# A change to a kernel

A Trainium2 kernel in Tile for eight cores. Each change is traced through the code before it is run; then its result is given, and at the end why.

## The inputs

From the reference program:

~~~python
kernel_name = 'mk_flamingo_gated_d1_seqx_r4_ed6da2'
~~~

The reference program's inputs, by name, type and shape, before any split over the cores:

~~~text
x: bfloat16 [8, 512, 512]
ctx_2048: bfloat16 [8, 1601, 512]
g_xattn: bfloat16 [1]
g_ffn: bfloat16 [1]
L0_xattn_wq: bfloat16 [512, 512]
L0_xattn_bq: bfloat16 [512]
L0_xattn_wkv: bfloat16 [1024, 512]
L0_xattn_bkv: bfloat16 [1024]
L0_xattn_wp: bfloat16 [512, 512]
L0_xattn_bp: bfloat16 [512]
L0_ffn_gate_w: bfloat16 [32, 512]
L0_ffn_gate_bias: bfloat16 [32]
L0_ffn_w1: bfloat16 [32, 512, 256]
L0_ffn_w2: bfloat16 [32, 256, 512]
L0_ffn_w3: bfloat16 [32, 512, 256]
L0_ffn_shared_gate: bfloat16 [512, 512]
L0_ffn_shared_up: bfloat16 [512, 512]
L0_ffn_shared_down: bfloat16 [512, 512]
~~~

## The kernel

This version passes the check below. Parts that the changes do not touch are left out, as marked.

~~~python
import numpy as np
import concourse.bass as bass
import concourse.tile as tile
from concourse import mybir
BF = mybir.dt.bfloat16
F16 = mybir.dt.float16
F32 = mybir.dt.float32
I32 = mybir.dt.int32
U32 = mybir.dt.uint32
ALU = mybir.AluOpType
ACTF = mybir.ActivationFunctionType
AX = mybir.AxisListType
PSUM = bass.MemoryType.PSUM
GROUPS = [list(range(8))]
MAGIC = 12582912.0
M = 1601
MT = 13
LAST = M - 12 * 128
# ... lines 19 to 24 stand in the diff
    return {
        "x": (ALLAX, None, None),
        "ctx_2048": (ALLAX, None, None),
        "L0_ffn_w1": (ALLAX, None, None),
        "L0_ffn_w2": (ALLAX, None, None),
        "L0_ffn_w3": (ALLAX, None, None),
    }
def mrows(i):
    return 128 if i < 12 else LAST
def kernel(tc, ins, outs):
# ... lines 35 to 41 stand in the diff
    wk_cm = tc.tile_pool(name="wk", bufs=2)
    wk = wk_cm.__enter__()
    sm_cm = tc.tile_pool(name="sm", bufs=4)
    sm = sm_cm.__enter__()
    att_cm = tc.tile_pool(name="att", bufs=1)
    att = att_cm.__enter__()
    ap_cm = tc.tile_pool(name="ap", bufs=2, reuse_waits="tile")
    ap = ap_cm.__enter__()
    hd_cm = tc.tile_pool(name="hd", bufs=1)
    hd = hd_cm.__enter__()
# ... lines 52 to 65 left out
    A.dma_start(out=wq[:, 0, :], in_=wqin[:, 0, :])
# ... lines 67 to 76 left out
    with nc.allow_non_contiguous_dma(reason="bias columns"):
        A.dma_start(out=bqc[:], in_=ins["L0_xattn_bq"][:].rearrange("(t p) -> p t", p=128))
    with nc.allow_non_contiguous_dma(reason="last row"):
        SY.dma_start(out=ctxT[:, :, 1600:1601], in_=cin[1600:1601, :].rearrange("o (k p) -> p k o", p=128))
    bvb = cst.tile([128, 512], BF, name="bvb")
    SY.dma_start(out=bvb[:], in_=ins["L0_xattn_bkv"][512:1024].unsqueeze(0).to_broadcast([128, 512]))
    SY.dma_start(out=gg[:, 0:1], in_=ins["g_xattn"][:].unsqueeze(0).to_broadcast([128, 1]))
    SY.dma_start(out=gg[:, 1:2], in_=ins["g_ffn"][:].unsqueeze(0).to_broadcast([128, 1]))
    bpb = cst.tile([128, 512], BF, name="bpb")
    SY.dma_start(out=bpb[:], in_=ins["L0_xattn_bp"][:].unsqueeze(0).to_broadcast([128, 512]))
    gbb = cst.tile([128, 32], BF, name="gbb")
    SY.dma_start(out=gbb[:], in_=ins["L0_ffn_gate_bias"][:].unsqueeze(0).to_broadcast([128, 32]))
# ... lines 89 to 95 left out
    A.activation(warm[:], nshift[:], ACTF.Exp)
    magic = cst.tile([128, 1], F32, name="magic")
    V.memset(magic[:], MAGIC)
    Di = cst.tile([128, 128], I32, name="Di")
    G.iota(Di[:], pattern=[[1, 128]], base=0, channel_multiplier=-1)
    mhalf = cst.tile([128, 1], F32, name="mhalf")
    G.memset(mhalf[:], -0.5)
# ... lines 103 to 105 left out
    V.tensor_single_scalar(ident[:], D[:], 0.0, op=ALU.is_equal)
    ident32 = cst.tile([128, 128], F32, name="ident32")
    V.tensor_copy(ident32[:], ident[:])
    ones32 = cst.tile([128, 128], F32, name="ones32")
    G.memset(ones32[:], 1.0)
    tri = cst.tile([128, 128], BF, name="tri")
    ones = cst.tile([128, 128], BF, name="ones")
    it32i = cst.tile([128, 32], I32, name="it32i")
    G.iota(it32i[:], pattern=[[1, 32]], base=0, channel_multiplier=0)
    it32 = cst.tile([128, 32], F32, name="it32")
    rowi = cst.tile([128, 1], I32, name="rowi")
    G.iota(rowi[:], pattern=[[0, 1]], base=0, channel_multiplier=1)
    rowf = cst.tile([128, 1], F32, name="rowf")
    zt = cst.tile([128, RW], BF, name="zt")
    dup = cst.tile([128, 2, 2, 2, 32], F32, name="dup")
    for pp_ in range(2):
        V.tensor_copy(dup[:, pp_], ident32[:, 64 * pp_:64 * pp_ + 64].rearrange("x (a d) -> x a d", d=32).unsqueeze(2).to_broadcast([128, 2, 2, 32]))
    lowi = cst.tile([128, 1], I32, name="lowi")
# ... lines 124 to 129 left out
    tg = cst.tile([128, 2], F32, name="tg")
    tgfh = cst.tile([128, 1], F32, name="tgfh")
    dloc = nc.dram_tensor("dloc", [32 * 128, RW], BF)
# ... lines 133 to 148 left out
    def run(*gens):
        gens = list(gens)
        while gens:
            for gn in list(gens):
                try:
                    next(gn)
                except StopIteration:
                    gens.remove(gn)
    def g_stats(src, tagp, res):
        st = sm.tile([128, 6], F32, name="st", tag="st" + tagp)
        V.bn_stats(st[:], src)
        yield
        mv = sm.tile([128, 2], F32, name="mv", tag="mv" + tagp)
        V.bn_aggr(mv[:], st[:])
        yield
        ve = sm.tile([128, 1], F32, name="ve", tag="ve" + tagp)
        V.tensor_single_scalar(ve[:], mv[:, 1:2], 1e-5, op=ALU.add)
        rstd = sm.tile([128, 1], F32, name="rstd", tag="rs" + tagp)
        G.tensor_tensor(out=rstd[:], in0=ve[:], in1=mhalf[:], op=ALU.pow)
        yield
        res["ln"] = (mv, rstd)
    def layer_stats(src, tagp):
        r = {}
        run(g_stats(src, tagp, r))
        return r["ln"]
    def round_clamp(src, inv, dst, eng):
        r1 = wk.tile([128, 512], F32, name="r1", tag="r1")
        if eng is A:
            A.activation(r1[:], src, ACTF.Identity, scale=inv, bias=magic[:])
        else:
            eng.tensor_scalar(out=r1[:], in0=src, scalar1=inv, scalar2=MAGIC, op0=ALU.mult, op1=ALU.add)
        V.tensor_scalar(out=dst, in0=r1[:], scalar1=-MAGIC, scalar2=127.0, op0=ALU.add, op1=ALU.min)
    def g_quant(src, tagp, res):
        am = sm.tile([128, 1], F32, name="am", tag="am" + tagp)
        V.tensor_reduce(out=am[:], in_=src, axis=AX.X, op=ALU.max, apply_absolute_value=True)
        yield
        V.tensor_single_scalar(am[:], am[:], 127.0 * 1e-8, op=ALU.max)
        yield
        inv = sm.tile([128, 1], F32, name="inv", tag="inv" + tagp)
        V.reciprocal(inv[:], am[:])
        yield
        V.tensor_single_scalar(inv[:], inv[:], 127.0, op=ALU.mult)
        s = sm.tile([128, 1], F32, name="s", tag="s" + tagp)
        V.tensor_single_scalar(s[:], am[:], 1.0 / 127.0, op=ALU.mult)
        yield
        res["q"] = (s, inv)
    def quant_scale(src, tagp):
        r = {}
        run(g_quant(src, tagp, r))
        return r["q"]
    def weight_scale(wt, o0, o1, s, inv, tagp):
        n = o1 - o0
        am = sm.tile([128, n], F32, name="am", tag="wam" + tagp, bufs=1)
        for o in range(o0, o1):
            V.tensor_reduce(out=am[:, o - o0:o - o0 + 1], in_=wt[:, o, :], axis=AX.X, op=ALU.max, apply_absolute_value=True)
            yield
        sh = sm.tile([128, n], BF, name="wsh", tag="wsh" + tagp, bufs=1)
        lo = sm.tile([128, n], F32, name="wlo", tag="wlo" + tagp, bufs=1)
        r = sm.tile([128, n], F32, name="wr", tag="wr" + tagp, bufs=1)
        V.tensor_single_scalar(s, am[:], 1.0 / 127.0, op=ALU.mult)
        yield
        for it in range(2):
            V.tensor_copy(sh[:], s)
            yield
            V.tensor_tensor(out=lo[:], in0=s, in1=sh[:], op=ALU.subtract)
            yield
            V.scalar_tensor_tensor(out=r[:], in0=sh[:], scalar=-127.0, in1=am[:], op0=ALU.mult, op1=ALU.add)
            yield
            V.scalar_tensor_tensor(out=r[:], in0=lo[:], scalar=-127.0, in1=r[:], op0=ALU.mult, op1=ALU.add)
            yield
            if it == 0:
                V.scalar_tensor_tensor(out=s, in0=r[:], scalar=1.0 / 127.0, in1=s, op0=ALU.mult, op1=ALU.add)
                yield
        V.tensor_single_scalar(am[:], am[:], 127.0 * 1e-8, op=ALU.max)
        yield
        V.tensor_single_scalar(s, s, 1e-8, op=ALU.max)
        yield
        f = sm.tile([128, n], F32, name="wf", tag="wf" + tagp, bufs=1)
        V.scalar_tensor_tensor(out=f[:], in0=am[:], scalar=-(2.0 ** -25), in1=r[:], op0=ALU.mult, op1=ALU.is_gt)
        yield
        V.tensor_single_scalar(r[:], r[:], 0.0, op=ALU.not_equal)
        yield
        V.scalar_tensor_tensor(out=f[:], in0=f[:], scalar=-2.0, in1=r[:], op0=ALU.mult, op1=ALU.add)
        yield
        V.tensor_scalar(out=f[:], in0=f[:], scalar1=2.0 ** -21, scalar2=1.0, op0=ALU.mult, op1=ALU.add)
        yield
        V.reciprocal(inv, am[:])
        yield
        V.scalar_tensor_tensor(out=inv, in0=inv, scalar=127.0, in1=f[:], op0=ALU.mult, op1=ALU.mult)
        yield
    q2 = att.tile([128, 8, 512], F16, name="q2")
    KT2 = att.tile([128, 8, MT * 128], F16, name="KT2", tag="KT2")
    Va = att.tile([128, MT, 16, 33], F16, name="Va", tag="Va")
    xqT = att.tile([128, 4, 512], BF, name="xqT", tag="xqT")
    sxb = att.tile([128, 512], F32, name="sxb")
    wpT = cst.tile([128, 4, 512], BF, name="wpT")
    swp = cst.tile([128, 512], F32, name="swp")
    gwT = cst.tile([128, 4, 32], F32, name="gwT")
# ... lines 247 to 251 left out
    osb = [None] * 4
    base = cst.tile([128, 4, 512], F32, name="base")
    selb = cst.tile([128, 4, 32], BF, name="selb")
    ps_cm = tc.tile_pool(name="ps", bufs=2, space=PSUM)
    ps = ps_cm.__enter__()
    pS_cm = tc.tile_pool(name="pS", bufs=2, space=PSUM)
    pS = pS_cm.__enter__()
    pA_cm = tc.tile_pool(name="pA", bufs=2, space=PSUM)
    pA = pA_cm.__enter__()
    def transpose4(src_fn, dst, rows=128, eng=None, clamp=False):
        pt = ps.tile([128, 4, 128], src_fn(0).dtype, name="pt", tag="m")
        for k in range(4):
            T.transpose(pt[:, k, :rows], src_fn(k), ident[:rows, :rows])
        if clamp:
            V.tensor_single_scalar(dst, pt[:, :, :rows], -127.0, op=ALU.max)
        elif eng is A:
            A.copy(dst, pt[:, :, :rows])
        else:
            V.tensor_copy(dst, pt[:, :, :rows])
    def bcast_row(s, dst, scalar=None):
        sdg = sm.tile([128, 128], F32, name="sdiag", tag="sdiag", bufs=2)
        V.tensor_single_scalar(sdg[:], ident32[:], s, op=ALU.mult)
        psx = ps.tile([128, 128], F32, name="psx", tag="m")
        T.matmul(psx[:], ones32[:], sdg[:], start=True, stop=True)
        if scalar is None:
            V.tensor_copy(dst, psx[:])
        else:
            V.tensor_single_scalar(dst, psx[:], scalar, op=ALU.mult)
    pre = {}
    def wq_pre(o0, o1, eng):
        yield from weight_scale(wq, o0, o1, swq[:, o0:o1, 0], invq[:, o0:o1], "q%d" % o0)
        for o in range(o0, o1):
            wqd = wk.tile([128, 512], BF, name="wqd", tag="wqd%d" % o, bufs=1)
            round_clamp(wq[:, o, :], invq[:, o:o + 1], wqd[:], eng)
# ... lines 286 to 291 stand in the diff
            T.transpose(pt[:, k, :], wqd[:, k * 128:(k + 1) * 128], ident[:])
        V.tensor_single_scalar(wqT[:, :, o * 128:(o + 1) * 128], pt[:], -127.0, op=ALU.max)
        if o:
            return
        dup_cols(wq0[:], wqT[:, :, 0:128])
        pd = ps.tile([128, 2, 2], F32, name="pd", tag="m")
        for pr in range(2):
            T.matmul(pd[:, pr, :], dup[:, pr].rearrange("x a r d -> x (a r d)"), swq[:, o, :], start=True, stop=True)
        V.tensor_copy(sb2[:, 2 * o:2 * o + 2, :], pd[:])
    def wp_pre():
        yield from weight_scale(wp, 0, 4, swpc[:], invp[:], "p")
        for o in range(4):
            wpd = wk.tile([128, 512], BF, name="wpd", tag="wqd%d" % o, bufs=1)
            round_clamp(wp[:, o, :], invp[:, o:o + 1], wpd[:], G)
# ... lines 306 to 311 stand in the diff
    def x_pre(t, eng):
        r = {}
        yield from g_stats(xs[:, t, :], "x", r)
        mv, rstd = r["ln"]
        xn = wk.tile([128, 512], F32, name="xn", tag="xn")
        V.tensor_scalar(out=xn[:], in0=xs[:, t, :], scalar1=mv[:, 0:1], scalar2=rstd[:], op0=ALU.subtract, op1=ALU.mult)
        yield
        yield from g_quant(xn[:], "x", r)
        s, inv = r["q"]
        xq = wk.tile([128, 512], BF, name="xq", tag="xq", bufs=3)
# ... lines 322 to 327 stand in the diff
    def dup_cols(dst, src):
        dv = dst.rearrange("p k (h r d) -> p k h r d", r=2, d=32)
        for r in range(2):
            V.tensor_copy(dv[:, :, :, r, :], src.rearrange("p k (h d) -> p k h d", d=32))
    def q_dup(pr, t0, t1):
        n = (t1 - t0) * 128
        pq = ps.tile([128, 512], F32, name="pq", tag="m")
        for k in range(4):
            T.matmul(pq[:, :n], wq0[:, k, pr * 128:(pr + 1) * 128], xqT[:, k, t0 * 128:t1 * 128], start=(k == 0), stop=(k == 3))
        qf = wk.tile([128, 512], F32, name="qf", tag="xn")
        V.scalar_tensor_tensor(out=qf[:, :n], in0=pq[:, :n], scalar=sb2[:, pr, 0:1], in1=sxb[:, t0 * 128:t1 * 128], op0=ALU.mult, op1=ALU.mult)
        qh = wk.tile([128, 512], F16, name="qh", tag="qh")
        V.tensor_single_scalar(qh[:, :n], qf[:, :n], sb2[:, pr, 1:2], op=ALU.add)
        V.scalar_tensor_tensor(out=qf[:, :n], in0=qh[:, :n], scalar=nlow[:], in1=qf[:, :n], op0=ALU.mult, op1=ALU.add)
        V.tensor_single_scalar(q2[:, pr, t0 * 128:t1 * 128], qf[:, :n], sb2[:, pr, 1:2], op=ALU.add)
    def q_proj(g, t0, t1):
        n = (t1 - t0) * 128
        pq = ps.tile([128, 512], F32, name="pq", tag="m")
        for k in range(4):
            T.matmul(pq[:, :n], wqT[:, k, g * 128:(g + 1) * 128], xqT[:, k, t0 * 128:t1 * 128], start=(k == 0), stop=(k == 3))
        qf = wk.tile([128, 512], F32, name="qf", tag="xn")
        V.scalar_tensor_tensor(out=qf[:, :n], in0=pq[:, :n], scalar=swq[:, g, 0:1], in1=sxb[:, t0 * 128:t1 * 128], op0=ALU.mult, op1=ALU.mult)
        qh = wk.tile([128, 2, 512], F16, name="qh", tag="qh2")
        V.tensor_single_scalar(qh[:, 0, :n], qf[:, :n], swq[:, g, 1:2], op=ALU.add)
        V.scalar_tensor_tensor(out=qh[:, 1, :n], in0=qf[:, :n], scalar=swq[:, g, 1:2], in1=qh[:, 0, :n], op0=ALU.add, op1=ALU.subtract)
        for h in range(4):
            for r in range(2):
                p0 = 64 * (h % 2) + 32 * r
                SY.dma_start(out=q2[p0:p0 + 32, 2 * g + h // 2, t0 * 128:t1 * 128], in_=qh[32 * h:32 * h + 32, r, :n])
    def k_dup(pr, c):
        n = 512 if c < 3 else LAST
        pk = ps.tile([128, 512], F32, name="pk", tag="m")
        for k in range(4):
            T.matmul(pk[:, :n], wk0[:, k, pr * 128:(pr + 1) * 128], ctxT[:, k, c * 512:c * 512 + n], start=(k == 0), stop=(k == 3))
        V.tensor_copy(KT2[:, pr, c * 512:c * 512 + n], pk[:, :n])
    ktg = {}
    def k_proj(g, c):
        n = 512 if c < 3 else LAST
        if c == 0:
            ktg[g] = att.tile([128, MT * 128], F16, name="KTg", tag="KTg", bufs=1)
        pk = ps.tile([128, 512], F32, name="pk", tag="m")
        for k in range(4):
            T.matmul(pk[:, :n], wkvT[:, k, g * 128:(g + 1) * 128], ctxT[:, k, c * 512:c * 512 + n], start=(k == 0), stop=(k == 3))
        V.tensor_copy(ktg[g][:, c * 512:c * 512 + n], pk[:, :n])
# ... lines 372 to 376 left out
    def v_proj(g, c):
        mts = list(range(c * 4, min(c * 4 + 4, MT)))
        r = 128 if c < 3 else LAST
        pv = ps.tile([128, 4, 128], F32, name="pv", tag="m")
        for j, i in enumerate(mts):
            for k in range(4):
                T.matmul(pv[:r, j, :], ctxT[:, k, i * 128:i * 128 + r], wkvT[:, k, 512 + g * 128:512 + (g + 1) * 128], start=(k == 0), stop=(k == 3))
        n = len(mts)
        (A.copy if g == 0 else V.tensor_copy)(Va[:r, c * 4:c * 4 + n, g * 4:g * 4 + 4, 0:32], pv[:r, 0:n, :].rearrange("p j (h d) -> p j h d", d=32))
    SCALE = 1.0 / float(np.sqrt(32.0))
    side = []
    done = set()
    def add(tag, fn, *args):
        side.append((tag, fn, args))
    def pop():
        if side:
            tag, fn, args = side.pop(0)
            fn(*args)
            done.add(tag)
    def need(*tags):
        for tag in tags:
            while tag not in done:
                assert side, tag
                pop()
    def base_prep():
        tbp = wk.tile([128, 512], F32, name="tbp", tag="xn")
        V.tensor_single_scalar(tbp[:], bpb[:], tg[:, 0:1], op=ALU.mult)
        for t in range(4):
            V.tensor_tensor(out=base[:, t, :], in0=xs[:, t, :], in1=tbp[:], op=ALU.add)
    mw = {}
    def gw_prep():
        transpose4(lambda k: gw[:, k * 128:(k + 1) * 128], gwT[:], rows=32)
    def expert_weights():
        hd_cm.__exit__(None, None, None)
        mw["cm"] = tc.tile_pool(name="mw", bufs=1)
        pool = mw["cm"].__enter__()
# ... lines 413 to 420 left out
    def ffn_weights():
        sh["sg"] = att.tile([128, 4, 512], BF, name="sg", tag="xqT")
        sh["su"] = att.tile([128, 4, 512], BF, name="su", tag="wqT")
        sh["sd"] = cst.tile([128, 4, 512], BF, name="sd")
        for n in ("sg", "su", "sd"):
            SY.dma_start(out=sh[n][:], in_=ins["L0_ffn_shared_" + {"sg": "gate", "su": "up", "sd": "down"}[n]].rearrange("(t p) c -> p t c", p=128))
    sh = {}
    def run_(fn, *a):
        run(fn(*a))
    pt = ps.tile([128, 4, 128], BF, name="pt", tag="m")
    for k in range(4):
        T.transpose(pt[:, k, :], wkv[:, k * 128:(k + 1) * 128], ident[:])
    wd = wk0[:].rearrange("p k (h r d) -> p k h r d", r=2, d=32)
    for r in range(2):
        A.copy(wd[:, :, :, r, :], pt[:].rearrange("p k (h d) -> p k h d", d=32))
    for i in range(4):
        transpose4(lambda k: ctx[:, i, k * 128:(k + 1) * 128], ctxT[:, :, i * 128:(i + 1) * 128], eng=A)
    run(x_pre(0, A), wq_pre(0, 1, A))
    G.memset(Va[:, :, :, 32:33], 1.0)
    x_prep(0)
    wq_prep(0)
    k_dup(0, 0)
# ... lines 443 to 462 stand in the diff
        add("", k_proj, g, 0)
        add("", k_proj, g, 1)
        add("", wq_prep, g)
        add("", k_proj, g, 2)
        add("kd%d" % g, k_proj, g, 3)
        add("q%d0" % g, q_proj, g, 0, 4)
        for c in range(4):
# ... lines 470 to 476 stand in the diff
        add("wp%d" % o, wp_prep, o)
    add("ffnw", ffn_weights)
    add("mw", expert_weights)
    add("late", late_consts)
    def qtag(g, qt):
        if g == 0:
            return "q01" if qt else None
        return "q%d0" % g
    units = []
    for g, qt in ((0, 0), (0, 1), (0, 2), (0, 3), (1, 0), (1, 1), (2, 0), (2, 1), (3, 0), (3, 1), (1, 2), (2, 2), (3, 2), (1, 3), (2, 3), (3, 3)):
        for c in range(4):
            for pair in range(2):
                units.append((g, qt, c, pair))
    avs = {}
    avn = {}
    live = {}
    def unit_S(u):
        g, qt, c, pair = u
        if c == 0 and pair == 0 and qtag(g, qt):
            need(qtag(g, qt))
        if g or c:
            need("kd%d" % g if g else "k0%d" % c)
        mts = list(range(c * 4, min(c * 4 + 4, MT)))
        r = 128 if c < 3 else LAST
        S = pS.tile([128, 2, 512], F32, name="S", tag="S")
        for j, mi in enumerate(mts):
            for a in range(2):
                T.matmul(S[:r, a, j * 128:(j + 1) * 128], KT2[64 * a:64 * a + 64, 2 * g + pair, mi * 128:mi * 128 + r],
                         q2[64 * a:64 * a + 64, 2 * g + pair, qt * 128:(qt + 1) * 128], start=True, stop=True, skip_group_check=True)
        live[u] = S
    def unit_exp(u):
        g, qt, c, pair = u
# ... lines 509 to 511 left out
        P = ap.tile([128, 2, 512], F16, name="P", tag="P", bufs=NP)
        A.activation(P[:r, :, :n], S[:r, :, :n], ACTF.Exp, scale=SCALE, bias=nshift[:r, :])
        live[u] = P
    def unit_AV(u):
        g, qt, c, pair = u
        need("v%d%d" % (g, c))
        mts = list(range(c * 4, min(c * 4 + 4, MT)))
        r = 128 if c < 3 else LAST
        if c == 0 and pair == 0:
            avs[(g, qt)] = pA.tile([128, 4, 33], F32, name="av", tag="av")
        av = avs[(g, qt)]
        P = live.pop(u)
        for a in range(2):
            h = pair * 2 + a
            for j, mi in enumerate(mts):
                T.matmul(av[:, h, :], P[:r, a, j * 128:(j + 1) * 128], Va[:r, mi, g * 4 + h, :], start=(c == 0 and pair == 0 and a == 0 and j == 0),
                         stop=(mi == MT - 1), skip_group_check=True)
        if c == 3 and pair == 1:
            if osb[qt] is None:
                osb[qt] = ap.tile([128, 512], F32, name="osb", tag="osb%d" % qt, bufs=1)
            rz = sm.tile([128, 4], F32, name="rz", tag="rz")
            V.reciprocal(rz[:], av[:, :, 32])
            V.tensor_tensor(out=osb[qt][:, g * 128:(g + 1) * 128].rearrange("p (h d) -> p h d", d=32), in0=av[:, :, 0:32],
# ... lines 535 to 694 stand in the diff
        unit_exp(units[n])
        unit_exp(units[n + 1])
        if n + 2 < NU:
            unit_S(units[n + 2])
            unit_S(units[n + 3])
# ... lines 700 to 715 stand in the diff
    moe = ap
    w1, w2, w3 = mw["w"]
    big = att.tile([128, 3, 8, RW], BF, name="big", tag="KT2")
    big2 = att.tile([128, 8, RW], BF, name="big2", tag="Va")
    recv = [big[:, 0], big[:, 1], big[:, 2], big2[:]]
    pM_cm = tc.tile_pool(name="pM", bufs=1, space=PSUM)
    pM = pM_cm.__enter__()
    pc = pM.tile([128, 32], F32, name="pc", tag="c")
    for u in range(4):
        T.matmul(pc[:], ones[:], selb[:, u, :], start=(u == 0), stop=(u == 3))
# ... lines 726 to 728 left out
    with tc.collective(replica_groups=GROUPS, shared_outs=[call[:]] + recv, sems=5) as cc:
        cc.remote_dma_broadcast_einops(call[:], cnt[:], remote_sem=cc.sems[0], rearrange="R p S f -> S p R f")
        dv = dloc[:, :].rearrange("(s i j) h -> i s j h", s=8, i=4)
# ... lines 732 to 739 left out
        V.tensor_tensor(out=bs[:, b, :], in0=bs[:, b - 1, :], in1=call[:, b - 1, :], op=ALU.add)
    bt8 = cst.tile([128, 8], F32, name="bt8")
    V.tensor_single_scalar(bt8[:], it32[:, 0:8], 8.0, op=ALU.mult)
    dump = cst.tile([128, 1], F32, name="dump")
    V.tensor_single_scalar(dump[:], rowf[:], 4096.0, op=ALU.add)
    for i in range(4):
        S8 = moe.tile([128, 8, 128], BF, name="S8", tag="row", bufs=1)
        for b in range(8):
            V.tensor_single_scalar(S8[:, b, :], D[:], bs[:, b, i:i + 1], op=ALU.is_equal)
        px = pM.tile([128, 4, 128], F32, name="px", tag="px")
        for ht in range(4):
            for b in range(8):
                T.matmul(px[:, ht, :], recv[i][:, b, ht * 128:(ht + 1) * 128], S8[:, b, :], start=(b == 0), stop=(b == 7))
        bo = sm.tile([128, 8], F32, name="bo", tag="bo")
        V.tensor_tensor(out=bo[:], in0=recv[i][:, :, 516], in1=bt8[:], op=ALU.mult)
        V.tensor_tensor(out=recv[i][:, :, 514], in0=recv[i][:, :, 514], in1=bo[:], op=ALU.add)
        pm = pM.tile([128, 8], F32, name="pm", tag="pm")
        for b in range(8):
            T.matmul(pm[:], S8[:, b, :], recv[i][:, b, 512:520], start=(b == 0), stop=(b == 7))
        xe = moe.tile([128, 4, 128], BF, name="xe", tag="hT0", bufs=1)
        V.tensor_copy(xe[:], px[:])
# ... lines 761 to 763 left out
        V.tensor_tensor(out=wgt[:], in0=meta[:, 0:1], in1=meta[:, 1:2], op=ALU.add)
        tk = sm.tile([128, 1], F32, name="tk", tag="tk")
        V.scalar_tensor_tensor(out=tk[:], in0=meta[:, 2:3], scalar=64.0, in1=meta[:, 3:4], op0=ALU.mult, op1=ALU.add)
        V.tensor_tensor(out=tk[:], in0=tk[:], in1=dump[:], op=ALU.subtract)
        V.scalar_tensor_tensor(out=tk[:], in0=tk[:], scalar=meta[:, 4:5], in1=dump[:], op0=ALU.mult, op1=ALU.add)
        tki = sm.tile([128, 1], I32, name="tki", tag="tki")
        V.tensor_copy(tki[:], tk[:])
        ph = pM.tile([128, 4, 128], F32, name="ph", tag="ph")
        for f in range(2):
            for k in range(4):
                T.matmul(ph[:, f, :], w1[:, i, k, f * 128:(f + 1) * 128], xe[:, k, :], start=(k == 0), stop=(k == 3))
        for f in range(2):
            for k in range(4):
                T.matmul(ph[:, 2 + f, :], w3[:, i, k, f * 128:(f + 1) * 128], xe[:, k, :], start=(k == 0), stop=(k == 3))
        eth = moe.tile([128, 2, 128], F32, name="eth", tag="th", bufs=1)
        A.activation(eth[:], ph[:, 0:2, :], ACTF.Tanh, scale=0.5)
        esl = moe.tile([128, 2, 128], F32, name="esl", tag="g1", bufs=1)
        V.scalar_tensor_tensor(out=esl[:], in0=eth[:], scalar=1.0, in1=ph[:, 0:2, :], op0=ALU.add, op1=ALU.mult)
        eg = moe.tile([128, 2, 128], BF, name="eg", tag="gt")
        V.tensor_tensor(out=eg[:], in0=ph[:, 2:4, :], in1=esl[:], op=ALU.mult)
        pob = pM.tile([128, 512], F32, name="pob", tag="pob")
        for f in range(2):
            T.matmul(pob[:], eg[:, f, :], w2[:, i, f, :], start=(f == 0), stop=(f == 1))
        ob = moe.tile([128, 512], BF, name="ob", tag="P", bufs=NP)
        V.tensor_single_scalar(ob[:], pob[:], wgt[:], op=ALU.mult)
        G.indirect_dma_start(out=zloc[:, :], out_offset=bass.IndirectOffsetOnAxis(ap=tki[:, 0:1], axis=0), in_=ob[:], in_offset=None,
# ... lines 790 to 793 left out
    fin = [ap.tile([128, 512], BF, name="fin%d" % t, tag="osb%d" % t, bufs=1) for t in range(4)]
# ... lines 795 to 800 left out
    for t in range(4):
        pz = pM.tile([128, 512], F32, name="pz", tag="pob")
        for b in range(8):
            T.matmul(pz[:], ident[:], zr[t][:, b, :], start=(b == 0), stop=(b == 7))
        V.tensor_tensor(out=fin[t][:], in0=pz[:], in1=base[:, t, :], op=ALU.add)
# ... lines 806 to 818 left out
~~~

## The check

Each version is built for the chip and then run in the instruction-level simulator with its race detector on. The run must end, and the outputs must be finite and agree with the reference within bounds. A version can fail by a data race, a semaphore race, a deadlock, NaN or inf, wrong values, a read of memory that it has not written, or a refusal by the build. The simulator fills memory that was never written with NaN and refuses most reads of bytes that still belong to an earlier tile. Tile gives a tile its slot at its first write; tiles of one tag take their slots in the order in which the code first writes them, while other ready work may be reordered; a deadlock over slots is found when the kernel is built.

## Change 1, to the kernel above

~~~diff
--- before.py
+++ after.py
@@ -19,6 +19,8 @@
 RW = 520
 NP = 6
 LAG = 3
+BG = 3
+TW = 4
 SHIFT = 10.0
 ALLAX = ("core_a", "core_b", "hbm")
 def input_shard_spec():
@@ -35,7 +37,7 @@
     nc = tc.nc
     V, A, G, T, SY = nc.vector, nc.scalar, nc.gpsimd, nc.tensor, nc.sync
     out = outs[0]
-    ms_cm = tc.manual_schedule(engines={mybir.EngineType.PE, mybir.EngineType.Activation, mybir.EngineType.SP, mybir.EngineType.DVE, mybir.EngineType.Pool})
+    ms_cm = tc.manual_schedule()
     ms_cm.__enter__()
     cst_cm = tc.tile_pool(name="cst", bufs=1)
     cst = cst_cm.__enter__()
@@ -286,6 +288,8 @@
             pre["wq", o] = wqd
             yield
     def wq_prep(o):
+        if o:
+            bg_done("pwq")
         wqd = pre["wq", o]
         pt = ps.tile([128, 4, 128], BF, name="pt", tag="m")
         for k in range(4):
@@ -306,6 +310,7 @@
             pre["wp", o] = wpd
             yield
     def wp_prep(o):
+        bg_done("pwp")
         wpd = pre["wp", o]
         transpose4(lambda k: wpd[:, k * 128:(k + 1) * 128], wpT[:, :, o * 128:(o + 1) * 128], clamp=True)
         bcast_row(swpc[:, o:o + 1], swp[:, o * 128:(o + 1) * 128], tg[:, 0:1])
@@ -322,6 +327,8 @@
         round_clamp(xn[:], inv[:], xq[:], eng)
         pre["x", t] = (s, xq)
     def x_prep(t):
+        if t:
+            bg_done("px%d" % t)
         s, xq = pre["x", t]
         transpose4(lambda k: xq[:, k * 128:(k + 1) * 128], xqT[:, :, t * 128:(t + 1) * 128], clamp=True)
         bcast_row(s[:], sxb[:, t * 128:(t + 1) * 128])
@@ -443,20 +450,35 @@
     q_dup(0, 0, 1)
     q_dup(1, 0, 1)
     k_dup(1, 0)
-    ms_cm.__exit__(None, None, None)
-    ms_cm = tc.manual_schedule(engines={mybir.EngineType.PE, mybir.EngineType.Activation, mybir.EngineType.SP})
-    ms_cm.__enter__()
-    run(x_pre(1, G), x_pre(2, G))
+    bgs = []
+    def bg(tag, gn):
+        bgs.append([tag, gn])
+    def bg_step(n, only=None):
+        for ent in list(bgs):
+            if only is not None and ent[0] not in only:
+                continue
+            for _ in range(n):
+                try:
+                    next(ent[1])
+                except StopIteration:
+                    bgs.remove(ent)
+                    done.add(ent[0])
+                    break
+    def bg_done(*tags):
+        while any(e[0] in tags for e in bgs):
+            bg_step(1, tags)
+    bg("px1", x_pre(1, G))
+    bg("px2", x_pre(2, G))
     add("v00", v_proj, 0, 0)
     for c in range(1, 4):
         add("kk", k_dup, 0, c)
         add("k0%d" % c, k_dup, 1, c)
         add("v0%d" % c, v_proj, 0, c)
-    add("", run_, x_pre, 3, G)
     add("", x_prep, 1)
     add("", x_prep, 2)
-    add("", run_, wq_pre, 1, 4, G)
+    add("", bg, "px3", x_pre(3, G))
     add("", x_prep, 3)
+    add("", bg, "pwq", wq_pre(1, 4, G))
     add("", q_dup, 0, 1, 4)
     add("q01", q_dup, 1, 1, 4)
     for g in range(1, 4):
@@ -470,7 +492,7 @@
             add("v%d%d" % (g, c), v_proj, g, c)
         if g == 1:
             add("", tg_prep)
-            add("", run_, wp_pre)
+            add("", bg, "pwp", wp_pre())
             add("base", base_prep)
             add("gw", gw_prep)
     for o in range(4):
@@ -535,160 +557,204 @@
                             in1=rz[:].unsqueeze(2).to_broadcast([128, 4, 32]), op=ALU.mult)
             V.tensor_tensor(out=osb[qt][:, g * 128:(g + 1) * 128], in0=osb[qt][:, g * 128:(g + 1) * 128], in1=bvb[:, g * 128:(g + 1) * 128], op=ALU.add)
     pid = G.partition_id()
+    zs = {}
     def tail(t):
-        z = {}
-        def s1():
-            s, inv = quant_scale(osb[t][:], "o")
-            z["s"] = s
-            oq = ap.tile([128, 512], BF, name="oq", tag="oq")
-            round_clamp(osb[t][:], inv[:], oq[:], V)
-            z["oq"] = oq
-        def s2():
-            oq = z["oq"]
-            z["oqT"] = ap.tile([128, 4, 128], BF, name="oqT", tag="oqT")
-            transpose4(lambda k: oq[:, k * 128:(k + 1) * 128], z["oqT"][:], clamp=True)
-        def s3():
-            po = ps.tile([128, 512], F32, name="po", tag="m")
+        z = zs[t] = {}
+        yield from g_quant(osb[t][:], "o", z)
+        s, inv = z["q"]
+        z["s"] = s
+        oq = ap.tile([128, 512], BF, name="oq", tag="oq")
+        round_clamp(osb[t][:], inv[:], oq[:], V)
+        z["oq"] = oq
+        for _ in range(TW):
+            yield
+        oq = z["oq"]
+        z["oqT"] = ap.tile([128, 4, 128], BF, name="oqT", tag="oqT")
+        transpose4(lambda k: oq[:, k * 128:(k + 1) * 128], z["oqT"][:], clamp=True)
+        yield
+        for _ in range(TW):
+            yield
+        po = ps.tile([128, 512], F32, name="po", tag="m")
+        for k in range(4):
+            T.matmul(po[:], z["oqT"][:, k, :], wpT[:, k, :], start=(k == 0), stop=(k == 3))
+        xt = wk.tile([128, 512], F32, name="xt", tag="xn")
+        V.scalar_tensor_tensor(out=xt[:], in0=po[:], scalar=z["s"][:], in1=swp[:], op0=ALU.mult, op1=ALU.mult)
+        yield
+        x1 = base[:, t, :]
+        V.tensor_tensor(out=x1, in0=xt[:], in1=x1, op=ALU.add)
+        yield
+        z["x1"] = x1
+        yield from g_stats(x1, "h", z)
+        mv, rstd = z["ln"]
+        row = ap.tile([128, 4, RW], BF, name="row", tag="row", bufs=1)
+        h32 = ap.tile([128, 512], F32, name="h32", tag="h32", bufs=1)
+        V.tensor_scalar(out=h32[:], in0=z["x1"], scalar1=mv[:, 0:1], scalar2=rstd[:], op0=ALU.subtract, op1=ALU.mult)
+        yield
+        V.tensor_copy(row[:, 0, 0:512], h32[:])
+        yield
+        for k in range(1, 4):
+            G.tensor_copy(row[:, k, 0:512], row[:, 0, 0:512])
+            yield
+        ph = ps.tile([128, 4, 128], F32, name="ph", tag="m")
+        for k in range(4):
+            T.transpose(ph[:, k, :], h32[:, k * 128:(k + 1) * 128], ident32[:])
+        hT32 = ap.tile([128, 4, 128], F32, name="hT32", tag="hT32", bufs=1)
+        V.tensor_copy(hT32[:], ph[:])
+        yield
+        z["row"], z["hT32"] = row, hT32
+        for _ in range(TW):
+            yield
+        hT = ap.tile([128, 4, 128], BF, name="hT", tag="hT%d" % t, bufs=1)
+        G.tensor_copy(hT[:], z["hT32"][:])
+        yield
+        z["hT"] = hT
+        pg = ps.tile([128, 32], F32, name="pg", tag="m")
+        for k in range(4):
+            T.matmul(pg[:], z["hT32"][:, k, :], gwT[:, k, :], start=(k == 0), stop=(k == 3))
+        sc = sm.tile([128, 32], F32, name="sc", tag="sc")
+        V.tensor_copy(sc[:], pg[:])
+        yield
+        z["sc"] = sc
+        sc = z["sc"]
+        A.activation(sc[:], sc[:], ACTF.Tanh, scale=0.5)
+        yield
+        sc = z["sc"]
+        V.tensor_scalar(out=sc[:], in0=sc[:], scalar1=0.5, scalar2=0.5, op0=ALU.mult, op1=ALU.add)
+        yield
+        scb = sm.tile([128, 32], F32, name="scb", tag="scb")
+        V.tensor_tensor(out=scb[:], in0=sc[:], in1=gbb[:], op=ALU.add)
+        yield
+        srt = sm.tile([128, 4, 8], F32, name="srt", tag="srt")
+        for gi in range(4):
+            V.max(out=srt[:, gi, :], in_=scb[:, gi * 8:(gi + 1) * 8])
+        gs = sm.tile([128, 8], F32, name="gs", tag="gs")
+        V.memset(gs[:], -3.0e38)
+        yield
+        V.tensor_tensor(out=gs[:, 0:4], in0=srt[:, :, 0], in1=srt[:, :, 1], op=ALU.add)
+        yield
+        gsr = sm.tile([128, 8], F32, name="gsr", tag="gsr")
+        V.max(out=gsr[:], in_=gs[:])
+        yield
+        gix = sm.tile([128, 8], U32, name="gix", tag="gix")
+        V.max_index(out=gix[:], in_max=gsr[:], in_values=gs[:])
+        yield
+        gixf = sm.tile([128, 2], F32, name="gixf", tag="gixf")
+        V.tensor_copy(gixf[:], gix[:, 0:2])
+        yield
+        gm = sm.tile([128, 2, 4], F32, name="gm", tag="gm")
+        V.tensor_tensor(out=gm[:], in0=it32[:, 0:4].unsqueeze(1).to_broadcast([128, 2, 4]), in1=gixf[:].unsqueeze(2).to_broadcast([128, 2, 4]), op=ALU.is_equal)
+        yield
+        gmask = sm.tile([128, 4], F32, name="gmask", tag="gmask")
+        V.tensor_tensor(out=gmask[:], in0=gm[:, 0, :], in1=gm[:, 1, :], op=ALU.add)
+        yield
+        tmp = sm.tile([128, 32], F32, name="tmp", tag="tmp")
+        V.tensor_tensor(out=tmp[:].rearrange("p (g e) -> p g e", e=8), in0=scb[:].rearrange("p (g e) -> p g e", e=8), in1=gmask[:].unsqueeze(2).to_broadcast([128, 4, 8]), op=ALU.mult)
+        yield
+        tv = sm.tile([128, 8], F32, name="tv", tag="tv")
+        V.max(out=tv[:], in_=tmp[:])
+        yield
+        tix = sm.tile([128, 8], U32, name="tix", tag="tix")
+        V.max_index(out=tix[:], in_max=tv[:], in_values=tmp[:])
+        yield
+        tixf = sm.tile([128, 4], F32, name="tixf", tag="tixf")
+        V.tensor_copy(tixf[:], tix[:, 0:4])
+        yield
+        oh = sm.tile([128, 4, 32], F32, name="oh", tag="oh", bufs=2)
+        V.tensor_tensor(out=oh[:], in0=it32[:].unsqueeze(1).to_broadcast([128, 4, 32]), in1=tixf[:].unsqueeze(2).to_broadcast([128, 4, 32]), op=ALU.is_equal)
+        yield
+        V.tensor_reduce(out=selb[:, t, :], in_=oh[:].rearrange("p k e -> p e k"), axis=AX.X, op=ALU.max)
+        yield
+        z["oh"], z["tixf"] = oh, tixf
+        for _ in range(TW):
+            yield
+        oh, sc = z["oh"], z["sc"]
+        pp = ps.tile([128, 32], F32, name="pp", tag="m")
+        for u in range(t + 1):
+            T.matmul(pp[:], tri[:] if u == t else ones[:], selb[:, u, :], start=(u == 0), stop=(u == t))
+        pk = sm.tile([128, 4, 32], F32, name="pk2", tag="pk2", bufs=2)
+        V.tensor_tensor(out=pk[:], in0=oh[:], in1=pp[:].unsqueeze(1).to_broadcast([128, 4, 32]), op=ALU.mult)
+        yield
+        lp = sm.tile([128, 4], F32, name="lp", tag="lp")
+        V.tensor_reduce(out=lp[:], in_=pk[:], axis=AX.X, op=ALU.add)
+        yield
+        bad = sm.tile([128, 4], F32, name="bad", tag="bad")
+        V.tensor_scalar(out=bad[:], in0=lp[:], scalar1=127.5, scalar2=1.0e6, op0=ALU.is_gt, op1=ALU.mult)
+        yield
+        V.tensor_tensor(out=lp[:], in0=lp[:], in1=bad[:], op=ALU.add)
+        yield
+        slot = sm.tile([128, 4], I32, name="slot", tag="slot")
+        V.scalar_tensor_tensor(out=slot[:], in0=z["tixf"][:], scalar=128.0, in1=lp[:], op0=ALU.mult, op1=ALU.add)
+        yield
+        z["slot"] = slot
+        ww = sm.tile([128, 4, 32], F32, name="ww", tag="ww", bufs=2)
+        V.tensor_tensor(out=ww[:], in0=oh[:], in1=sc[:].unsqueeze(1).to_broadcast([128, 4, 32]), op=ALU.mult)
+        yield
+        wts = sm.tile([128, 4], F32, name="wts", tag="wts")
+        V.tensor_reduce(out=wts[:], in_=ww[:], axis=AX.X, op=ALU.add)
+        yield
+        wsum = sm.tile([128, 1], F32, name="wsum", tag="wsum")
+        V.tensor_reduce(out=wsum[:], in_=wts[:], axis=AX.X, op=ALU.add)
+        yield
+        V.tensor_single_scalar(wsum[:], wsum[:], 1e-20, op=ALU.add)
+        yield
+        V.reciprocal(wsum[:], wsum[:])
+        yield
+        V.tensor_tensor(out=wsum[:], in0=wsum[:], in1=tg[:, 1:2], op=ALU.mult)
+        yield
+        V.tensor_single_scalar(wts[:], wts[:], wsum[:], op=ALU.mult)
+        yield
+        row = z["row"]
+        V.tensor_copy(row[:, :, 512], wts[:])
+        yield
+        V.tensor_tensor(out=row[:, :, 513], in0=wts[:], in1=row[:, :, 512], op=ALU.subtract)
+        yield
+        G.memset(row[:, :, 514:515], float(t * 2))
+        yield
+        G.tensor_copy(row[:, :, 515], rowf[:].to_broadcast([128, 4]))
+        yield
+        G.memset(row[:, :, 516:517], 1.0)
+        yield
+        G.memset(row[:, :, 517:RW], 0.0)
+        yield
+        for k in range(4):
+            G.indirect_dma_start(out=dloc[:, :], out_offset=bass.IndirectOffsetOnAxis(ap=slot[:, k:k + 1], axis=0), in_=row[:, k, :], in_offset=None,
+                                 bounds_check=4095, oob_is_err=False)
+            yield
+    def shared(t):
+        z = zs[t]
+        p1 = ps.tile([128, 4, 128], F32, name="p1", tag="m")
+        for f in range(4):
             for k in range(4):
-                T.matmul(po[:], z["oqT"][:, k, :], wpT[:, k, :], start=(k == 0), stop=(k == 3))
-            xt = wk.tile([128, 512], F32, name="xt", tag="xn")
-            V.scalar_tensor_tensor(out=xt[:], in0=po[:], scalar=z["s"][:], in1=swp[:], op0=ALU.mult, op1=ALU.mult)
-            x1 = base[:, t, :]
-            V.tensor_tensor(out=x1, in0=xt[:], in1=x1, op=ALU.add)
-            z["x1"] = x1
-            z["ln"] = layer_stats(x1, "h")
-        def s4():
-            mv, rstd = z["ln"]
-            row = ap.tile([128, 4, RW], BF, name="row", tag="row", bufs=1)
-            h32 = ap.tile([128, 512], F32, name="h32", tag="h32", bufs=1)
-            V.tensor_scalar(out=h32[:], in0=z["x1"], scalar1=mv[:, 0:1], scalar2=rstd[:], op0=ALU.subtract, op1=ALU.mult)
-            V.tensor_copy(row[:, 0, 0:512], h32[:])
-            for k in range(1, 4):
-                G.tensor_copy(row[:, k, 0:512], row[:, 0, 0:512])
-            ph = ps.tile([128, 4, 128], F32, name="ph", tag="m")
+                T.matmul(p1[:, f, :], sh["sg"][:, k, f * 128:(f + 1) * 128], z["hT"][:, k, :], start=(k == 0), stop=(k == 3))
+        g1 = ap.tile([128, 4, 128], F32, name="g1", tag="g1", bufs=1)
+        V.tensor_copy(g1[:], p1[:])
+        yield
+        z["g1"] = g1
+        th = ap.tile([128, 4, 128], F32, name="th", tag="th", bufs=1)
+        A.activation(th[:], z["g1"][:], ACTF.Tanh, scale=0.5)
+        yield
+        V.scalar_tensor_tensor(out=th[:], in0=th[:], scalar=1.0, in1=z["g1"][:], op0=ALU.add, op1=ALU.mult)
+        yield
+        z["sl"] = th
+        p2 = ps.tile([128, 4, 128], F32, name="p2", tag="m")
+        for f in range(4):
             for k in range(4):
-                T.transpose(ph[:, k, :], h32[:, k * 128:(k + 1) * 128], ident32[:])
-            hT32 = ap.tile([128, 4, 128], F32, name="hT32", tag="hT32", bufs=1)
-            V.tensor_copy(hT32[:], ph[:])
-            z["row"], z["hT32"] = row, hT32
-        def s5():
-            hT = ap.tile([128, 4, 128], BF, name="hT", tag="hT%d" % t, bufs=1)
-            G.tensor_copy(hT[:], z["hT32"][:])
-            z["hT"] = hT
-            pg = ps.tile([128, 32], F32, name="pg", tag="m")
-            for k in range(4):
-                T.matmul(pg[:], z["hT32"][:, k, :], gwT[:, k, :], start=(k == 0), stop=(k == 3))
-            sc = sm.tile([128, 32], F32, name="sc", tag="sc")
-            V.tensor_copy(sc[:], pg[:])
-            z["sc"] = sc
-        def s6():
-            sc = z["sc"]
-            A.activation(sc[:], sc[:], ACTF.Tanh, scale=0.5)
-        def s7():
-            sc = z["sc"]
-            V.tensor_scalar(out=sc[:], in0=sc[:], scalar1=0.5, scalar2=0.5, op0=ALU.mult, op1=ALU.add)
-            scb = sm.tile([128, 32], F32, name="scb", tag="scb")
-            V.tensor_tensor(out=scb[:], in0=sc[:], in1=gbb[:], op=ALU.add)
-            srt = sm.tile([128, 4, 8], F32, name="srt", tag="srt")
-            for gi in range(4):
-                V.max(out=srt[:, gi, :], in_=scb[:, gi * 8:(gi + 1) * 8])
-            gs = sm.tile([128, 8], F32, name="gs", tag="gs")
-            V.memset(gs[:], -3.0e38)
-            V.tensor_tensor(out=gs[:, 0:4], in0=srt[:, :, 0], in1=srt[:, :, 1], op=ALU.add)
-            gsr = sm.tile([128, 8], F32, name="gsr", tag="gsr")
-            V.max(out=gsr[:], in_=gs[:])
-            gix = sm.tile([128, 8], U32, name="gix", tag="gix")
-            V.max_index(out=gix[:], in_max=gsr[:], in_values=gs[:])
-            gixf = sm.tile([128, 2], F32, name="gixf", tag="gixf")
-            V.tensor_copy(gixf[:], gix[:, 0:2])
-            gm = sm.tile([128, 2, 4], F32, name="gm", tag="gm")
-            V.tensor_tensor(out=gm[:], in0=it32[:, 0:4].unsqueeze(1).to_broadcast([128, 2, 4]), in1=gixf[:].unsqueeze(2).to_broadcast([128, 2, 4]), op=ALU.is_equal)
-            gmask = sm.tile([128, 4], F32, name="gmask", tag="gmask")
-            V.tensor_tensor(out=gmask[:], in0=gm[:, 0, :], in1=gm[:, 1, :], op=ALU.add)
-            tmp = sm.tile([128, 32], F32, name="tmp", tag="tmp")
-            V.tensor_tensor(out=tmp[:].rearrange("p (g e) -> p g e", e=8), in0=scb[:].rearrange("p (g e) -> p g e", e=8), in1=gmask[:].unsqueeze(2).to_broadcast([128, 4, 8]), op=ALU.mult)
-            tv = sm.tile([128, 8], F32, name="tv", tag="tv")
-            V.max(out=tv[:], in_=tmp[:])
-            tix = sm.tile([128, 8], U32, name="tix", tag="tix")
-            V.max_index(out=tix[:], in_max=tv[:], in_values=tmp[:])
-            tixf = sm.tile([128, 4], F32, name="tixf", tag="tixf")
-            V.tensor_copy(tixf[:], tix[:, 0:4])
-            oh = sm.tile([128, 4, 32], F32, name="oh", tag="oh", bufs=2)
-            V.tensor_tensor(out=oh[:], in0=it32[:].unsqueeze(1).to_broadcast([128, 4, 32]), in1=tixf[:].unsqueeze(2).to_broadcast([128, 4, 32]), op=ALU.is_equal)
-            V.tensor_reduce(out=selb[:, t, :], in_=oh[:].rearrange("p k e -> p e k"), axis=AX.X, op=ALU.max)
-            z["oh"], z["tixf"] = oh, tixf
-        def s8():
-            oh, sc = z["oh"], z["sc"]
-            pp = ps.tile([128, 32], F32, name="pp", tag="m")
-            for u in range(t + 1):
-                T.matmul(pp[:], tri[:] if u == t else ones[:], selb[:, u, :], start=(u == 0), stop=(u == t))
-            pk = sm.tile([128, 4, 32], F32, name="pk2", tag="pk2", bufs=2)
-            V.tensor_tensor(out=pk[:], in0=oh[:], in1=pp[:].unsqueeze(1).to_broadcast([128, 4, 32]), op=ALU.mult)
-            lp = sm.tile([128, 4], F32, name="lp", tag="lp")
-            V.tensor_reduce(out=lp[:], in_=pk[:], axis=AX.X, op=ALU.add)
-            bad = sm.tile([128, 4], F32, name="bad", tag="bad")
-            V.tensor_scalar(out=bad[:], in0=lp[:], scalar1=127.5, scalar2=1.0e6, op0=ALU.is_gt, op1=ALU.mult)
-            V.tensor_tensor(out=lp[:], in0=lp[:], in1=bad[:], op=ALU.add)
-            slot = sm.tile([128, 4], I32, name="slot", tag="slot")
-            V.scalar_tensor_tensor(out=slot[:], in0=z["tixf"][:], scalar=128.0, in1=lp[:], op0=ALU.mult, op1=ALU.add)
-            z["slot"] = slot
-            ww = sm.tile([128, 4, 32], F32, name="ww", tag="ww", bufs=2)
-            V.tensor_tensor(out=ww[:], in0=oh[:], in1=sc[:].unsqueeze(1).to_broadcast([128, 4, 32]), op=ALU.mult)
-            wts = sm.tile([128, 4], F32, name="wts", tag="wts")
-            V.tensor_reduce(out=wts[:], in_=ww[:], axis=AX.X, op=ALU.add)
-            wsum = sm.tile([128, 1], F32, name="wsum", tag="wsum")
-            V.tensor_reduce(out=wsum[:], in_=wts[:], axis=AX.X, op=ALU.add)
-            V.tensor_single_scalar(wsum[:], wsum[:], 1e-20, op=ALU.add)
-            V.reciprocal(wsum[:], wsum[:])
-            V.tensor_tensor(out=wsum[:], in0=wsum[:], in1=tg[:, 1:2], op=ALU.mult)
-            V.tensor_single_scalar(wts[:], wts[:], wsum[:], op=ALU.mult)
-            row = z["row"]
-            V.tensor_copy(row[:, :, 512], wts[:])
-            V.tensor_tensor(out=row[:, :, 513], in0=wts[:], in1=row[:, :, 512], op=ALU.subtract)
-            G.memset(row[:, :, 514:515], float(t * 2))
-            G.tensor_copy(row[:, :, 515], rowf[:].to_broadcast([128, 4]))
-            G.memset(row[:, :, 516:517], 1.0)
-            G.memset(row[:, :, 517:RW], 0.0)
-            for k in range(4):
-                G.indirect_dma_start(out=dloc[:, :], out_offset=bass.IndirectOffsetOnAxis(ap=slot[:, k:k + 1], axis=0), in_=row[:, k, :], in_offset=None,
-                                     bounds_check=4095, oob_is_err=False)
-        def s9():
-            p1 = ps.tile([128, 4, 128], F32, name="p1", tag="m")
-            for f in range(4):
-                for k in range(4):
-                    T.matmul(p1[:, f, :], sh["sg"][:, k, f * 128:(f + 1) * 128], z["hT"][:, k, :], start=(k == 0), stop=(k == 3))
-            g1 = ap.tile([128, 4, 128], F32, name="g1", tag="g1", bufs=1)
-            V.tensor_copy(g1[:], p1[:])
-            z["g1"] = g1
-        def s10():
-            th = ap.tile([128, 4, 128], F32, name="th", tag="th", bufs=1)
-            A.activation(th[:], z["g1"][:], ACTF.Tanh, scale=0.5)
-            V.scalar_tensor_tensor(out=th[:], in0=th[:], scalar=1.0, in1=z["g1"][:], op0=ALU.add, op1=ALU.mult)
-            z["sl"] = th
-        def s11():
-            p2 = ps.tile([128, 4, 128], F32, name="p2", tag="m")
-            for f in range(4):
-                for k in range(4):
-                    T.matmul(p2[:, f, :], sh["su"][:, k, f * 128:(f + 1) * 128], z["hT"][:, k, :], start=(k == 0), stop=(k == 3))
-            gt = ap.tile([128, 4, 128], BF, name="gt", tag="gt")
-            V.tensor_tensor(out=gt[:], in0=p2[:], in1=z["sl"][:], op=ALU.mult)
-            z["gt"] = gt
-        def s12():
-            p3 = ps.tile([128, 512], F32, name="p3", tag="m")
-            for f in range(4):
-                T.matmul(p3[:], z["gt"][:, f, :], sh["sd"][:, f, :], start=(f == 0), stop=(f == 3))
-            V.scalar_tensor_tensor(out=base[:, t, :], in0=p3[:], scalar=tgfh[:], in1=z["x1"], op0=ALU.mult, op1=ALU.add)
-        return [s1, s2, s3, s4, s5, s6, s7, s8, s9, s10, s11, s12]
+                T.matmul(p2[:, f, :], sh["su"][:, k, f * 128:(f + 1) * 128], z["hT"][:, k, :], start=(k == 0), stop=(k == 3))
+        gt = ap.tile([128, 4, 128], BF, name="gt", tag="gt")
+        V.tensor_tensor(out=gt[:], in0=p2[:], in1=z["sl"][:], op=ALU.mult)
+        yield
+        z["gt"] = gt
+        p3 = ps.tile([128, 512], F32, name="p3", tag="m")
+        for f in range(4):
+            T.matmul(p3[:], z["gt"][:, f, :], sh["sd"][:, f, :], start=(f == 0), stop=(f == 3))
+        V.scalar_tensor_tensor(out=base[:, t, :], in0=p3[:], scalar=tgfh[:], in1=z["x1"], op0=ALU.mult, op1=ALU.add)
+        yield
     NU = len(units)
-    sharedq = []
     def after_AV(u):
         g, qt, c, pair = u
         if (g, c, pair) == (3, 3, 1) and qt < 3:
             need("late")
-            st = tail(qt)
-            for f in st[:8]:
-                add("t", f)
-            sharedq.extend(st[8:])
+            bg("tail%d" % qt, tail(qt))
     unit_S(units[0])
     unit_S(units[1])
     for n in range(0, NU, 2):
@@ -700,16 +766,18 @@
         for m in (n, n + 1):
             unit_AV(units[m])
             after_AV(units[m])
+        bg_step(BG)
         pop()
+        bg_step(BG)
         if n < 80:
             pop()
     while side:
         pop()
-    st = tail(3)
-    for f in st[:8]:
-        f()
-    for f in sharedq + st[8:]:
-        f()
+    while bgs:
+        bg_step(1)
+    for _ in tail(3):
+        pass
+    run(*[shared(t) for t in range(4)])
     ms_cm.__exit__(None, None, None)
     pA_cm.__exit__(None, None, None)
     pS_cm.__exit__(None, None, None)
~~~

### Trace

1. The diff, in order.
 - Constants `BG = 3` and `TW = 4` are added.
 - `tc.manual_schedule()` replaces the form with five named engines. The later switch to PE, Activation and SP is removed, so one manual region runs to the tails.
 - `wq_prep`, `wp_prep` and `x_prep` gain `bg_done`. Among the tags they touch are `wqd0..3`, `xq` and `m`.
 - `bgs`, `bg`, `bg_step` and `bg_done` are new. `x_pre`, `wq_pre(1, 4, G)` and `wp_pre` become generators that advance a few steps at a time.
 - `tail(t)` becomes a generator, and `shared(t)` is split out. Among the tags they touch are `xn`, `row`, `h32`, `hT32`, `g1`, `th`, `gt`, `m` and the `sm` tags.
 - The main loop gets `bg_step(BG)` before each `pop()`. The end drains `bgs`, runs `tail(3)`, then runs the four `shared` generators interleaved.

2. Manual region. The passing code left DVE and Pool out of the second region, so their ready work could be reordered around a write waiting for a slot. The new code never narrows the region. Its first form listed all five engines, and the argument-less form reads as every engine. DVE then executes in code order. The Trainium skill states for PSUM that the ScalarE, VectorE and GpSimdE queues are strict FIFO, so a waiting DVE instruction holds everything behind it. The question for every tag is whether a tile is first written, in code order, before the last reader of the slot's old tile.

3. `x_pre` and tag `xn` (`wk`, 2 slots). px1 and px2 each write `xn` and read it through `round_clamp` several yields later. `q_dup` also uses `xn`, but it is queued behind `x_prep` 1, 2 and 3, whose `bg_done` finishes px1, px2 and px3. At most two `xn` tiles are open, and `xq` has 3 slots. That suspicion closes.

4. `wq_pre(1, 4, G)`. It writes `tag="wqd%d" % o` for o = 1, 2, 3, each `bufs=1`. `wq_prep(1)` calls `bg_done("pwq")`, which completes all three writes at that point. Their readers are the transposes of `wq_prep(1)`, `wq_prep(2)` and `wq_prep(3)`, queued in the g = 1, 2 and 3 blocks.

5. `wp_pre` writes `wpd` under the same tags, `wqd0..3`, one slot each. Is each slot's old reader emitted earlier? That needs the position of each step, so the `side` queue is numbered.
 - 1 v00; 2 to 10 the kk, k0 and v0 entries; 11 and 12 x_prep 1 and 2; 13 bg px3; 14 x_prep 3; 15 bg pwq; 16 and 17 q_dup.
 - g = 1: 18, 19 k_proj; 20 wq_prep(1); 21, 22 k_proj; 23 q10; 24 to 27 v1; 28 tg_prep; 29 bg pwp; 30 base; 31 gw.
 - g = 2: 32, 33 k_proj; 34 wq_prep(2); 35, 36 k_proj; 37 q20; 38 to 41 v2.
 - g = 3: 42, 43 k_proj; 44 wq_prep(3); 45, 46 k_proj; 47 q30; 48 to 51 v3; then 52 to 55 wp_prep.

6. The loop by hand, with iteration i = n/2.
 - i = 0: `need("k01")` pops 1 to 3, then two pops, reaching 5.
 - i = 1: `need("k02")` pops 6, then 7 and 8.
 - i = 2: `need("k03")` pops 9, then 10 and 11.
 - i = 3: the S of (0,1) needs q01, which pops 12 to 17; then 18 and 19.
 - i = 4: 20 and 21. i = 5: 22 and 23. i = 6: 24 and 25. i = 7: 26 and 27.
 - i = 8: 28 and 29. Entry 29 is the second pop, so pwp takes no step in this iteration.
 - i = 9: 30, 31. i = 10: 32, 33. i = 11: 34, 35. i = 12: 36, 37.
 No `need` pulls further here: groups (0,1), (0,2) and (0,3) need only q01 and g = 0 tags.

7. pwp's steps. `weight_scale` over n = 4 yields 4 times for the reduces and once for `s`, making 5. The first trip of `it` yields 5 and the second 4, making 14. The two clamps make 16. The four `f`/`r` operations make 20. The reciprocal and the last product make 22. Then o = 0 is step 23, o = 1 step 24, o = 2 step 25 and o = 3 step 26. Each iteration gives 2 × 3 = 6 steps: 6 after i = 9, 12, 18, and 24 after i = 12. The first `bg_step(3)` of i = 13 performs steps 25 and 26.

8. The slots at those steps.
 - `wqd0`: its reader was `wq_prep(0)`, before the loop. Free.
 - `wqd1`: `wq_prep(1)` is pop 20. Free.
 - `wqd2`: `wq_prep(2)` is pop 34, at i = 11, before step 25. Ordered, by two iterations.
 - `wqd3`: `wq_prep(3)` is pop 44. At i = 13 only 37 pops are done, and 44 comes at i = 16. The `wpd` of o = 3 is first written while wq's third tile still awaits its transposes.

9. Does that wait close a cycle? The write is `V.tensor_scalar(out=dst, ...)` in `round_clamp`, on DVE. It waits for the PE transposes `T.transpose(pt[:, k, :], wqd[...], ident[:])` of pop 44. Before those, pops 38 to 41 (v2) and 42, 43 (k_proj 3) each take a PSUM tile of tag `m` from `ps`, `bufs=2`. They are emptied by `V.tensor_copy`, since g is not 0, all behind the blocked write on DVE. The third such tile cannot get a slot, so PE stops before pop 44. DVE waits for PE and PE waits for DVE. PE is in code order too, so nothing passes.

10. Could the passing code have met this? There `run_(wp_pre)` emitted the same early write at one pop, but DVE was outside the manual set, so the evacuation copies could go ahead of it. The removed narrowing is what released it.

11. Other places, briefly. In `tail`, `xt` is written and read before its yield, with no long-held `xn`. `row`, `h32` and `hT32` have one slot each, and the next tail reaches them only after many steps. The interleaved `shared` generators use `g1` and `th` with one slot: `shared(1)` writes `g1` on DVE before `shared(0)` emits its `V.scalar_tensor_tensor` that reads the old `g1`. With DVE in order, that read lies behind the blocked write, which is a second cycle of the same kind. `g1[:]` is copied from PSUM on DVE, so this one needs no count.

12. Weighing. Two slot cycles are expected: `wqd3` at i = 13, and `g1` in the round-robin of `shared`. Both hold on every run if DVE keeps code order, and the build finds them before any value is computed. The remaining doubt is what the argument-less region covers. The forecast is a deadlock at build, the `wqd3` cycle met first.

Verdict before the run: it deadlocks (chance of passing: 5 in 100).

### Result

The version deadlocked.

~~~text
concourse.bass_interp.DeadlockException: Deadlock detected!
Tile big_3961 (needed by I-3975, InstRemoteDMABroadcastHostgenTriggerAnt from kernel.py::797) is waiting for a slot of tag 'KT2' of pool 'att' (bufs=1); all of that tag's slots are held by KT2_193.
Tile big2_3962 (needed by I-3975, InstRemoteDMABroadcastHostgenTriggerAnt from kernel.py::797) is waiting for a slot of tag 'Va' of pool 'att' (bufs=1); all of that tag's slots are held by Va_194.
Tile wpd_1342 (needed by I-1345, InstTensorScalarPtr from kernel.py::182) is waiting for a slot of tag 'wqd3' of pool 'wk' (bufs=1); all of that tag's slots are held by wqd_812.
Tile pv_1408 (needed by I-1409, InstMatmult from kernel.py::390) is waiting for a slot of tag 'm' of pool 'ps' (bufs=2); all of that tag's slots are held by pv_1346, pv_1364.
If the tiles on a line above must be live at the same time, raise bufs= for their tag or give some of them another tag.
Core 0, ins I-1363, InstTensorCopy from kernel.py::392 deadlocked waiting for instruction I-1345, InstTensorScalarPtr from kernel.py::182 to start in instruction I-1363
Core 0, ins I-1381, InstTensorCopy from kernel.py::392 deadlocked waiting for instruction I-1363, InstTensorCopy from kernel.py::392 to start in instruction I-1381
Core 0, ins I-1410, InstMatmult from kernel.py::390 deadlocked waiting for instruction I-1409, InstMatmult from kernel.py::390 to start in instruction I-1410
Core 0, ins I-1411, InstMatmult from kernel.py::390 deadlocked waiting for instruction I-1410, InstMatmult from kernel.py::390 to start in instruction I-1411
Core 0, ins I-1415, InstMatmult from kernel.py::390 deadlocked waiting for instruction I-1414, InstMatmult from
~~~

## Trying a fix

Steps 8 and 9 found it: wpd_1342 awaits wqd_812; I-1363 trails I-1345 on DVE, so pv_1408 lacks a slot. The message is cut. The repair tried here puts each slot's old readers first, also for `g1`, `th`, `gt` in `shared` and `row`, which tail 1 writes at tail 0's step 44.

~~~diff
--- before.py
+++ after.py
@@ -486,4 +486,6 @@
         add("", k_proj, g, 1)
         add("", wq_prep, g)
+        if g == 3:
+            add("", bg, "pwp", wp_pre())
         add("", k_proj, g, 2)
         add("kd%d" % g, k_proj, g, 3)
@@ -493,5 +495,4 @@
         if g == 1:
             add("", tg_prep)
-            add("", bg, "pwp", wp_pre())
             add("base", base_prep)
             add("gw", gw_prep)
@@ -587,4 +588,6 @@
         yield from g_stats(x1, "h", z)
         mv, rstd = z["ln"]
+        while t and "tail%d" % (t - 1) not in done:
+            yield
         row = ap.tile([128, 4, RW], BF, name="row", tag="row", bufs=1)
         h32 = ap.tile([128, 512], F32, name="h32", tag="h32", bufs=1)
@@ -778,5 +781,6 @@
     for _ in tail(3):
         pass
-    run(*[shared(t) for t in range(4)])
+    for t in range(4):
+        run(shared(t))
     ms_cm.__exit__(None, None, None)
     pA_cm.__exit__(None, None, None)
~~~

`wp_pre` now starts after `wq_prep(3)`, and `wp_prep(0)` still finishes it. Each tail waits before `row` until its predecessor is in `done`; the drain of `bgs` ends tail 2 before tail 3. One `shared` at a time closes `g1`, `th` and `gt`. No tile is added, so space is unchanged. Left-out lines such as `tg_prep`, now also under Pool order, could hide another cycle, but the printed tags show none; a pass is likely. Chance of passing: 85 in 100.

The patched version passed the check.

The run confirms that the patched version builds and passes in the simulator; it was not run on a chip. The patch cures the fault, and no hunk was tested alone. It gives up the early start of `pwp`, the overlap of tails from the `h32` write on and the interleaving of `shared`. "at tail 0's step 44" is one short: `bg_step` advances tail 0 first, to step 45.

## Why change 1 failed

The deciding rule comes from code and message: in an in-order stream, a slot's next first write, which waits for the slot's old readers, must not precede those readers or anything they need. In the passing kernel DVE was outside the manual set after the prologue, so the evacuation copies could go ahead of a write that waited. The same rule covers `row`, `g1`, `th` and `gt`, whose cycles rest on the code alone.

On a chip. The build stops while the instructions are being ordered, so no program exists and nothing reaches a chip.

The trace in hindsight. The forecast was right, with the right cause, decided by steps 5 to 9. The result supports step 2's reading of the argument-less form.

Step 11 is false twice. "`xt` is written and read before its yield": no `yield` stands between its write and the end of that step, but its read into `x1` comes after that `yield`. "only after many steps" wrongly closes `row`: `tail(1)` trails `tail(0)` by 4 iterations, 24 steps, while more than 40 separate the first `row` write from its DMAs. Step 12's "Two slot cycles" misses this one, and `th` and `gt` in `shared` would close cycles too. Step 1's "become generators" is false too: `x_pre`, `wq_pre` and `wp_pre` already were generators, and only the way they are driven changed.

The `g1` and `row` cycles follow from the code; no run met them. The patched version has neither: it holds a later tail before its `row` tile until the tail before it is done, and runs each `shared(t)` alone.

To carry over. When a change puts another engine into code order and spreads work over generators, number the queue and check, for each reused tag, that the old tile's last reader is emitted before the new tile's first write in its slot, or else that neither that reader nor anything it waits for is held up behind that write.
